# A change to a kernel

A Trainium2 kernel in raw Bass. Each change is traced through the code before it is run; then its result is given, and at the end why.

## The inputs

From the reference program:

~~~python
kernel_name = 'mk_adaln_d2_jaxref_r4_15f364'
~~~

The reference program's inputs, by name, type and shape:

~~~text
L0_attn_x: float32 [2, 1024, 512]
L0_attn_Wk: float32 [64, 512]
L0_attn_Wv: float32 [64, 512]
L0_attn_Wq: float32 [64, 512]
L0_attn_Wa_w: float32 [64, 512]
L0_attn_Wa_b: float32 [64]
L0_attn_lam: float32 [64]
L0_attn_norm_w: float32 [64]
L0_attn_Wo: float32 [512, 64]
L0_ffn_w_gate_up: float32 [4096, 512]
L0_ffn_w_proj: float32 [512, 2048]
L0_c: float32 [2, 512]
L0_wmod: float32 [512, 3072]
L1_attn_time_decay: float32 [512]
L1_attn_time_first: float32 [512]
L1_attn_time_mix_key: float32 [1, 1, 512]
L1_attn_time_mix_value: float32 [1, 1, 512]
L1_attn_time_mix_receptance: float32 [1, 1, 512]
L1_attn_Wk: float32 [512, 512]
L1_attn_Wv: float32 [512, 512]
L1_attn_Wr: float32 [512, 512]
L1_attn_Wo: float32 [512, 512]
L1_ffn_wq_gate: int32 [1408, 512]
L1_ffn_s_gate: float32 [1408]
L1_ffn_wq_up: int32 [1408, 512]
L1_ffn_s_up: float32 [1408]
L1_ffn_wq_down: int32 [512, 1408]
L1_ffn_s_down: float32 [512]
L1_c: float32 [2, 512]
L1_wmod: float32 [512, 3072]
~~~

## The kernel

This version passes the check below. Parts that the changes do not touch are left out, as marked.

~~~python
from contextlib import ExitStack
import concourse.bass as bass
from concourse import mybir
F32 = mybir.dt.float32
BF16 = mybir.dt.bfloat16
F16 = mybir.dt.float16
I32 = mybir.dt.int32
ALU = mybir.AluOpType
ACT = mybir.ActivationFunctionType
AX = mybir.AxisListType
P = 128
B, S, D = 2, 1024, 512
KD = D // P
NS = 64
TG = 512
# ... lines 16 to 18 left out
NT = B * S // P
NC = S // P
H0 = 2048
H1 = 1408
M0, M1 = H0 // P, H1 // P
GROUP = 64
MID = P // 2 - 1
REFINE = 5
# ... lines 27 to 33 left out
class Count:
    def __init__(self, eng, sem, start=0):
        self.eng, self.sem, self.start, self.n = eng, sem, start, 0
# ... lines 37 to 41 left out
    def link(self, ins):
        self.did(ins)
        self.settle()
def prime(eng, *sems):
# ... lines 46 to 51 stand in the diff
        return ctx.enter_context(nc.psum_tensor(name, shape, dt))
# ... lines 53 to 99 stand in the diff
    block = ctx.enter_context(nc.Block())
    @block.sync
    def _(sp):
# ... lines 103 to 116 stand in the diff
    @block.gpsimd
    def _(pool):
        params = [(lam[:], dram["lam"].partition_broadcast(P)), (keep["bab"][:], dram["wab"].partition_broadcast(P)),
                  (sdown[:], dram["sdown"].partition_broadcast(P)),
                  (keep["normw"][:], dram["normw"].rearrange("(p a) -> p a", a=1)),
                  (sgu[:, 0], dram["sgate"]),
                  (sgu[:, 1], dram["sup"]),
# ... lines 124 to 126 left out
        for dst, src in params:
            pool.dma_start(dst, src).then_inc(params_in, 16)
        nc.gpsimd.memset(ident[:], 0.0).then_inc(consts, 1)
        nc.gpsimd.memset(ones[:], 1.0).then_inc(consts, 1)
        nc.gpsimd.memset(groupmean[:], 1.0 / GROUP).then_inc(consts, 1)
        nc.gpsimd.memset(mask[:], 0.5).then_inc(consts, 1)
# ... lines 133 to 139 left out
        nc.gpsimd.affine_select(out=cum[:], in_=ones[:], compare_op=ALU.is_ge, fill=0.0, base=0,
                                pattern=[[1, P]], channel_multiplier=-1).then_inc(consts, 1)
        nc.gpsimd.affine_select(out=mask[:, 0:2], in_=mask[:, 0:2], compare_op=ALU.is_gt, fill=0.0, base=0,
                                pattern=[[0, 2], [1, P]], channel_multiplier=-1).then_inc(consts, 1)
        nc.gpsimd.affine_select(out=mask[:, 2], in_=mask[:, 2], compare_op=ALU.is_ge, fill=0.0, base=0,
                                pattern=[[1, P]], channel_multiplier=-1).then_inc(consts, 1)
        nc.gpsimd.affine_select(out=groupmean[:, 0:GROUP], in_=groupmean[:, 0:GROUP], compare_op=ALU.is_gt,
# ... lines 147 to 158 stand in the diff
        nc.scalar.activation(ctmp[:], cT[:], ACT.Tanh, scale=0.5).then_inc(c_tanh, 1)
        act.wait_ge(params_in, 16 * 9)
        nc.scalar.activation(lam[:], lam[:], ACT.Exp, scale=-1.0).then_inc(lam_exp, 1)
# ... lines 162 to 186 stand in the diff
                dst = ps[n_out % 2]
# ... lines 188 to 207 stand in the diff
        dve.wait_ge(c_tanh, 1)
        dve.wait_ge(c_in, 32)
        c.link(nc.vector.scalar_tensor_tensor(ctmp[:], ctmp[:], 1.0, cT[:], ALU.add, ALU.mult))
        nc.vector.tensor_scalar(csilu[:], ctmp[:], 0.5, None, ALU.mult).then_inc(c_silu, 1)
        dve.wait_ge(c_silu, 1)
        nc.vector.tensor_copy(cbc[:].rearrange("p l k b n -> p (l k b) n"),
# ... lines 214 to 217 left out
        nc.vector.reciprocal(lam[:], lam[:]).then_inc(lam_sig, 1)
        dve.wait_ge(lam_sig, 1)
        nc.vector.tensor_scalar(lam[:], lam[:], 1e-8, None, ALU.add).then_inc(lam_sig, 2)
        dve.wait_ge(lam_ln, 1)
        nc.vector.tensor_scalar(keep["loga4"][:], lam[:], 4.0, None, ALU.mult).then_inc(dve_steps, 1)
        c.n += 1
        dve.wait_ge(decay_exp, 1)
        c.did(nc.vector.tensor_scalar(keep["wdecay"][:], decay[:], -1.0, None, ALU.mult))
        dve.wait_ge(params_in, 16 * 9)
        dve.wait_ge(consts, 10)
# ... lines 228 to 235 stand in the diff
                if b is None:
                    kind = KIND[j]
                    dst = keep["modv"][:, la * 4 + kind].rearrange("p f b -> p (f b)")
                    one, scale = (1.0 if kind in (1, 3) else 0.0), (HS if kind >= 2 else 1.0)
                    nc.vector.tensor_scalar(dst, src[:, 0:KD * B], one, scale, ALU.add, ALU.mult).then_inc(mod_out, 1)
                else:
                    c.link(nc.vector.tensor_scalar(gsgn[:], src[:], 0.0, 2.0, ALU.is_ge, ALU.mult))
# ... lines 243 to 245 left out
                    last = nc.vector.scalar_tensor_tensor(gate, gsgn[:], -1.0, gmag[:], ALU.add, ALU.mult)
                    c.link(last)
                    if (la, j) == (1, 5):
                        last = nc.vector.scalar_tensor_tensor(gate, gate, 1.0 / NSCALE, sdown[:], ALU.mult, ALU.mult)
                    else:
                        last = nc.vector.tensor_scalar(gate, gate, {(0, 2): 1.0, (0, 5): 1.0 / NSCALE, (1, 2): 0.5}[la, j],
# ... lines 252 to 270 stand in the diff
    def pb(name, shape, dt=F32):
        return ctx.enter_context(nc.psum_tensor(name, shape, dt))
    def sem(name):
        return ctx.enter_context(nc.semaphore(name))
    x = sb("ln_x", [P, NJ, D])
# ... lines 276 to 283 left out
    z, la = sb("gate_z", [P, NJ, NS]), sb("log_alpha", [P, NJ, NS])
# ... lines 285 to 306 left out
    block = ctx.enter_context(nc.Block())
    @block.sync
    def _(sp):
        with sp.Fori(0, NG) as g:
            sp.wait_ge(t_full, g * KD + 1)
            sp.dma_start(x[:], dram["x"][bass.ds(g * TG, TG), :].rearrange("(j p) d -> p j d", p=P)).then_inc(x_in, 16)
    @block.vector
    def _(dve):
        prime(dve, tilde_ready, v_out, l_out)
        with dve.Fori(0, NG) as g:
# ... lines 317 to 325 left out
            nc.vector.tensor_scalar(var[:], mv[:, :, 1], EPS_LN, None, ALU.add).then_inc(var_ready, 1)
# ... lines 327 to 329 left out
            for j in range(NJ):
                nc.vector.tensor_scalar(xn[:, j], x[:, j], rstd[:, j:j + 1], nmr[:, j:j + 1],
                                        ALU.mult, ALU.add).then_inc(xn_ready, 1)
            dve.wait_ge(proj, g + 2)
            nc.vector.tensor_tensor(z[:], pp[:, :, 3 * NS:], keep["bab"][:].unsqueeze(1).broadcast_to([P, NJ, NS]),
                                    ALU.add).then_inc(z_ready, 1)
            nc.vector.tensor_copy(scan["v"][:, bass.ds(g * NJ, NJ)], pp[:, :, 2 * NS:3 * NS]).then_inc(v_out, 1)
# ... lines 337 to 344 left out
            nc.vector.scalar_tensor_tensor(la[:], z[:], 1.0, keep["loga4"][:].unsqueeze(1).broadcast_to([P, NJ, NS]),
                                           ALU.add, ALU.mult).then_inc(la_ready, 1)
            dve.wait_ge(la_ready, g + 1)
            dve.wait_ge(cum_ready, g + 1)
            nc.vector.tensor_tensor(lprev[:], pc, la[:], ALU.subtract).then_inc(lp_ready, 1)
# ... lines 350 to 356 left out
            nc.vector.tensor_tensor(qy[:], scan["kq"][:, bass.ds(g * NJ, NJ), 1], up[:], ALU.mult).then_inc(tilde_ready, 1)
# ... lines 358 to 360 left out
            nc.vector.tensor_reduce(scan["span"][:, bass.ds(2 * g, 1)], upin[:], AX.XY, ALU.max).then_inc(tilde_ready, 1)
            nc.vector.tensor_reduce(scan["span"][:, bass.ds(2 * g + 1, 1)], down[:], AX.XY, ALU.max).then_inc(tilde_ready, 1)
            for j in range(NJ):
                dve.wait_ge(l_full, g * NJ + j + 2)
                nc.vector.tensor_tensor(scan["LT"][:, bass.ds(g * NJ + j, 1)].rearrange("p o k t -> p (o k) t"),
                                        pl[j % 2][:, 0:3 * P].rearrange("p (k t) -> p k t", t=P),
                                        keep["mask"][:], ALU.mult).then_inc(l_out, 1)
        assert c.n == LN, c.n
    @block.gpsimd
    def _(pool):
        nc.gpsimd.memset(power[:], -0.5).then_inc(power_ready, 1)
        pool.wait_ge(power_ready, 1)
        with pool.Fori(0, NG) as g:
            pool.wait_ge(var_ready, g + 1)
            nc.gpsimd.tensor_tensor(rstd[:], var[:], power[:, 0:NJ], ALU.pow).then_inc(rstd_ready, 1)
            pool.wait_ge(norm_ready, g + 1)
            nc.gpsimd.tensor_tensor(inorm[:], norm[:], power[:].rearrange("p (j k) -> p j k", k=2), ALU.pow
                                    ).then_inc(inorm_ready, 1)
    @block.scalar
    def _(act):
        prime(act, bt_kept, kt_out, exps_ready)
        with act.Fori(0, NG) as g:
            b = g // GB
            for k in range(KD):
                act.wait_ge(t_full, g * KD + k + 2)
                if k == 0:
                    act.wait_ge(proj, g + 1)
                nc.scalar.activation(hT[:, k], pt[k % 2][:], ACT.Identity, scale=keep["modv"][:, 1, k, bass.ds(b, 1)],
                                     bias=keep["modv"][:, 0, k, bass.ds(b, 1)]).then_inc(h_ready, 1)
            act.wait_ge(v_out, g + 2)
            nc.scalar.activation(sq[:].rearrange("p j k d -> p j (k d)"), pp[:, :, 0:2 * NS],
                                 ACT.Square).then_inc(sq_ready, 1)
            act.wait_ge(z_ready, g + 1)
            nc.scalar.activation(z[:], z[:], ACT.Tanh, scale=0.5).then_inc(tanh_z, 1)
            act.wait_ge(la_ready, g + 1)
            nc.scalar.activation(scan["al"][:, bass.ds(g * NJ, NJ)], la[:], ACT.Exp).then_inc(alpha_ready, 1)
            act.wait_ge(cum_ready, g + 1)
            act.wait_ge(tilde_ready, g * 6 + 1)
            act.wait_ge(lp_ready, g + 1)
            nc.scalar.activation(up[:], pc, ACT.Exp)
            nc.scalar.activation(down[:], pc, ACT.Exp, scale=-1.0)
            nc.scalar.activation(eh[:, bass.ds(g * NJ, NJ)], pe_sum, ACT.Exp)
            nc.scalar.activation(upin[:], lprev[:], ACT.Exp).then_inc(exps_ready, 1)
            act.wait_ge(tilde_ready, g * 6 + 4 + 1)
            nc.scalar.activation(scan["bt"][:, bass.ds(g * NJ, NJ)], bt[:], ACT.Copy).then_inc(bt_kept, 1)
            for j in range(NJ):
                act.wait_ge(kt_full, g * NJ + j + 1)
                act.wait_ge(l_full, g * NJ + 1)
                nc.scalar.activation(scan["kqT"][:, bass.ds(g * NJ + j, 1)].rearrange("p o k t -> p (o k t)"),
                                     pt[j % 2][0:NS, 0:3 * P], ACT.Copy)
                nc.scalar.activation(btT[:, j], pt[j % 2][0:NS, 3 * P:], ACT.Copy).then_inc(kt_out, 1)
# ... lines 412 to 421 left out
    def _(pe):
        prime(pe, t_full, proj, l_full)
        with pe.Fori(0, NG) as g:
# ... lines 425 to 434 left out
            for j in range(NJ):
                for k in range(KD):
                    mm = nc.tensor.matmul(pp[:, j], hT[:, k, j * P:(j + 1) * P], keep["w4"][:, k, :],
                                          start=(k == 0), stop=(k == KD - 1))
            mm.then_inc(proj, 1)
            pe.wait_ge(la_ready, g + 1)
            pe.wait_ge(exps_ready, g + 1)
            nc.tensor.matmul(pc.rearrange("p j d -> p (j d)"), keep["cum"][:], la[:].rearrange("p j d -> p (j d)"),
                             start=True, stop=True)
            for j in range(NJ):
                mm = nc.tensor.matmul(pe_sum[:, j], la[:, j], keep["half"][:], start=True, stop=True)
            mm.then_inc(cum_ready, 1)
            pe.wait_ge(tilde_ready, g * 6 + 4 + 1)
            for j in range(NJ):
                if j >= 2:
                    pe.wait_ge(kt_out, g * NJ + j - 1 + 1)
                dst = pt[j % 2][0:NS, :]
                nc.tensor.matmul(dst[:, 0:P], kt[:, j, 0], keep["ident"][:], start=True, stop=True)
                nc.tensor.transpose(dst[:, P:2 * P], kt[:, j, 1], keep["ident"][:])
                nc.tensor.transpose(dst[:, 2 * P:3 * P], qy[:, j], keep["ident"][:])
                nc.tensor.transpose(dst[:, 3 * P:], bt[:, j], keep["ident"][:]).then_inc(kt_full, 1)
# ... lines 456 to 462 stand in the diff
        return ctx.enter_context(nc.psum_tensor(name, shape, dt))
    def sem(name):
        return ctx.enter_context(nc.semaphore(name))
    R = REFINE + 1
    state = [sb(f"state{b}", [NS, 2, NS]) for b in range(B)]
    kept = [sb(f"kept{b}", [NS, NS]) for b in range(B)]
    base = [sb(f"base{b}", [P, 2, NS]) for b in range(B)]
# ... lines 470 to 477 left out
    change, size = sb("change", [P, NT]), sb("size", [P, NT])
    okt, okp = sb("okt", [P, NT]), sb("okp", [P, 4])
    okrow = sb("okrow", [1, 4])
# ... lines 481 to 487 stand in the diff
    squared = [sem(f"squared{b}") for b in range(B)]
    gated = [sem(f"gated{b}") for b in range(B)]
    w_ready = [sem(f"w_ready{b}") for b in range(B)]
# ... lines 491 to 497 left out
    ok_steps, ok_t = sem("ok_steps"), sem("ok_t")
    lt = [sb(f"now_lt{b}", [P, 2, 3, P]) for b in range(B)]
    kqt = [sb(f"now_kqt{b}", [NS, 2, 3, P]) for b in range(B)]
# ... lines 501 to 506 stand in the diff
    @block.sync
    def _(sp):
        def load(n, p):
            for b in range(B):
# ... lines 511 to 527 stand in the diff
        c.did(nc.vector.tensor_copy(g1[:], eh[:, :, 1]))
        c.settle()
        for b in range(B):
            lo, hi = b * NC, (b + 1) * NC - 1
# ... lines 532 to 534 left out
        with dve.Fori(0, NC // 2) as i:
            for p in range(2):
                n = i * 2 + p
                for r in range(R):
                    for b in range(B):
                        t = n + b * NC
                        dve.wait_ge(resid[b], n * R + r + 1)
                        if r == 0:
                            nc.vector.tensor_tensor(base[b][:], tile(scan["v"], t).broadcast_to([P, 2, NS]), pr[b],
# ... lines 544 to 549 stand in the diff
                        dve.wait_ge(res_out[b], n * R + r + 2)
                        if r == 0:
                            dve.wait_ge(y_full[b], n + 1)
# ... lines 553 to 558 stand in the diff
                    nc.vector.tensor_tensor(dw[b][:], w[b][:, 0], w[b][:, 1], ALU.subtract).then_inc(dw_ready[b], 1)
                    dve.wait_ge(h_full[b], n + 1)
                    dve.wait_ge(kept_ready[b], n + 1)
                    nc.vector.scalar_tensor_tensor(state[b][:, 1 - p], ph[b], gh[:, bass.ds(t, 1)], kept[b][:],
                                                   ALU.mult, ALU.add).then_inc(h_out[b], 1)
        for b in range(B):
            dve.wait_ge(checked[b], NC + 1)
# ... lines 566 to 569 left out
        c.link(nc.vector.tensor_scalar(okp[:, 2:3], okp[:, 1:2], SPAN, None, ALU.is_le))
        c.link(nc.vector.tensor_tensor(okp[:, 3:4], okp[:, 0:1], okp[:, 2:3], ALU.mult))
        dve.wait_ge(ok_t, 1)
        c.link(nc.vector.tensor_reduce(okrow[:, 0:1], pf[0:1, :], AX.X, ALU.min))
        c.link(nc.vector.tensor_copy(keep["settled"][:], okrow[:, 0:1]))
    @block.scalar
# ... lines 576 to 581 stand in the diff
                n = i * 2 + p
                for b in range(B):
                    t = n + b * NC
                    act.wait_ge(h_out[b], n + 1)
                    nc.scalar.activation(kept[b][:], state[b][:, p], ACT.Copy, scale=g1[:, bass.ds(t, 1)]
                                         ).then_inc(kept_ready[b], 1)
                for r in range(R):
                    for b in range(B):
                        src = base[b] if r == 0 else res[b]
                        act.wait_ge(res_out[b], n * R + r + 2)
                        nc.scalar.activation(esq[b][:], src[:, 1], ACT.Square, accum_out=err[b][:]).then_inc(squared[b], 1)
# ... lines 593 to 598 stand in the diff
                    nc.scalar.activation(junk[b][:, 0], dw[b][:], ACT.Square, accum_out=change[:, bass.ds(t, 1)])
                    act.wait_ge(w_ready[b], n * R + R)
                    nc.scalar.activation(junk[b][:, 1], w[b][:, REFINE % 2], ACT.Square,
                                         accum_out=size[:, bass.ds(t, 1)]).then_inc(checked[b], 1)
                    act.wait_ge(y_full[b], n + 2)
                    nc.scalar.activation(tile(keep["y"], t).rearrange("p o d -> p (o d)"), py[b], ACT.Copy
                                         ).then_inc(y_out[b], 1)
    @block.tensor
    def _(pe):
# ... lines 608 to 610 left out
        with pe.Fori(0, NC // 2) as i:
            for p in range(2):
                n = i * 2 + p
                for r in range(R):
                    for b in range(B):
                        t = n + b * NC
                        if r == 0:
                            pe.wait_ge(h_out[b], n + 1)
                            pe.wait_ge(loaded[b][p], 48 * i + 48)
                            pe.wait_ge(res_out[b], n * R + 1)
                        else:
                            pe.wait_ge(w_ready[b], n * R + r)
                            pe.wait_ge(res_out[b], n * R + r + 1)
                        for kind in range(2):
                            if r == 0:
                                lhs, rhs = kqt[b][:, p, kind], state[b][:, p]
                            else:
# ... lines 628 to 633 stand in the diff
                    pe.wait_ge(w_ready[b], n * R + R)
                    nc.tensor.matmul(ph[b], bts[b][:, p], wf,
                                     start=True, stop=True).then_inc(h_full[b], 1)
                for b in range(B):
                    t = n + b * NC
# ... lines 639 to 645 left out
        nc.tensor.transpose(pf[0:1, :], okp[:, 3:4], keep["ident"][:]).then_inc(ok_t, 1)
def general_scan(nc, keep, scan, ctx):
    def sb(name, shape, dt=F32):
        return ctx.enter_context(nc.sbuf_tensor(name, shape, dt))
    def pb(name):
        return ctx.enter_context(nc.psum_tensor(name, [P, TG], F32))
    def sem(name):
        return ctx.enter_context(nc.semaphore(name))
    rows = sb("gs_rows", [P, 4, NS])
    cols = sb("gs_cols", [NS, 4, P])
    beta = sb("gs_beta", [NS, P])
    h = sb("gs_h", [NS, P])
    first = sb("gs_first", [NS, NT])
# ... lines 659 to 664 left out
        sem(n) for n in ("gs_started", "rows_ready", "cols_full", "cols_ready", "beta_ready"))
    h_ready, read_full, e_ready, err_full, gate_ready, w_ready, diag_ready, spread_full, decay_ready = (
        sem(n) for n in ("h_ready", "read_full", "e_ready", "err_full", "gate_ready", "gw_ready", "diag_ready",
                         "spread_full", "decay_ready"))
    y_full, y_out, back_full, back_out = (sem(n) for n in ("gy_full", "gy_out", "back_full", "back_out"))
    block = ctx.enter_context(nc.Block())
    @block.vector
    def _(dve):
        with dve.If(dve.value_load(keep["settled"][:]) == 0):
            nc.vector.memset(h[:], 0.0).then_inc(started, 1)
            for n in range(NT):
                nc.vector.memset(first[:, n:n + 1], 0.0 if n % NC == 0 else 1.0).then_inc(started, 1)
            dve.wait_ge(started, NT + 1)
            with dve.Fori(0, NT) as n:
                nc.vector.tensor_copy(rows[:, 0:2], scan["kq"][:, bass.ds(n, 1)].rearrange("p o k d -> p (o k) d"))
                nc.vector.tensor_copy(rows[:, 2:3], scan["al"][:, bass.ds(n, 1)])
                nc.vector.tensor_copy(rows[:, 3:4], scan["v"][:, bass.ds(n, 1)]).then_inc(rows_ready, 1)
                dve.wait_ge(cols_full, n + 1)
                nc.vector.tensor_copy(cols[:].rearrange("p k t -> p (k t)"), p_cols[0:NS, :]).then_inc(cols_ready, 1)
                dve.wait_ge(cols_ready, n + 1)
                nc.vector.tensor_scalar(beta[:], cols[:, 2], -0.5, 0.5, ALU.mult, ALU.add).then_inc(beta_ready, 1)
                nc.vector.tensor_scalar(h[:], h[:], first[:, bass.ds(n, 1)], None, ALU.mult).then_inc(h_ready, 1)
                dve.wait_ge(beta_ready, n * 2 + 1)
                nc.vector.tensor_tensor(beta[:], beta[:], cols[:, 0], ALU.mult).then_inc(beta_ready, 1)
                with dve.Fori(0, P) as t:
# ... lines 690 to 692 left out
                    nc.vector.tensor_scalar(e[:], p_read[0:NS, 0:2], -1.0, cols[:, 3, bass.ds(t, 1)],
                                            ALU.mult, ALU.add).then_inc(e_ready, 1)
# ... lines 695 to 699 left out
                    nc.vector.scalar_tensor_tensor(w[:], gate[:], 1.0, e[:, 0:1], ALU.add, ALU.mult).then_inc(w_ready, 1)
# ... lines 701 to 705 left out
                    nc.vector.scalar_tensor_tensor(h[:], p_spread[0:NS, 0:P], beta[:, bass.ds(t, 1)], decayed[:],
                                                   ALU.mult, ALU.add).then_inc(h_ready, 1)
# ... lines 708 to 714 left out
    def _(act):
        with act.If(act.value_load(keep["settled"][:]) == 0):
            with act.Fori(0, NT) as n:
                with act.Fori(0, P) as t:
                    act.wait_ge(err_full, n * P + t + 1)
                    nc.scalar.activation(gate[:], p_err[0:NS, 0:1], ACT.Tanh, scale=0.5 / SURPRISE).then_inc(gate_ready, 1)
    @block.tensor
    def _(pe):
        with pe.If(pe.value_load(keep["settled"][:]) == 0):
            ident, ones = keep["ident"], keep["ones"]
            with pe.Fori(0, NT) as n:
                pe.wait_ge(rows_ready, n + 1)
                for i in range(4):
                    mm = nc.tensor.matmul(p_cols[0:NS, i * P:(i + 1) * P], rows[:, i], ident[:], start=True, stop=True)
                mm.then_inc(cols_full, 1)
                with pe.Fori(0, P) as t:
                    s = n * P + t
                    pe.wait_ge(cols_ready, n + 1)
                    pe.wait_ge(h_ready, s + n + 1)
                    nc.tensor.matmul(p_read[:, 0:2], h[:], cols[:, 0:2, bass.ds(t, 1)].rearrange("p k o -> p (k o)"),
                                     start=True, stop=True).then_inc(read_full, 1)
                    pe.wait_ge(e_ready, s + 1)
                    nc.tensor.matmul(p_err[:, 0:1], e[:, 1:2].broadcast_to([NS, P]), e[:, 1:2],
                                     start=True, stop=True).then_inc(err_full, 1)
                    pe.wait_ge(diag_ready, s + 1)
                    nc.tensor.matmul(p_spread[:, 0:P], ones[0:NS, :], diag[:], start=True, stop=True
                                     ).then_inc(spread_full, 1)
                    pe.wait_ge(h_ready, s + n + 2)
                    nc.tensor.matmul(p_y[:, 0:1], h[:], cols[:, 1, bass.ds(t, 1)], start=True, stop=True
                                     ).then_inc(y_full, 1)
                pe.wait_ge(y_out, (n + 1) * P)
                nc.tensor.matmul(p_back[:, 0:NS], yT[:], ident[0:NS, 0:NS], start=True, stop=True).then_inc(back_full, 1)
def groups(nc, dram, keep, ctx):
    def sb(name, shape, dt=F32):
        return ctx.enter_context(nc.sbuf_tensor(name, shape, dt))
    def pb(name, shape, dt=F32):
        return ctx.enter_context(nc.psum_tensor(name, shape, dt))
    def sem(name):
        return ctx.enter_context(nc.semaphore(name))
# ... lines 754 to 761 left out
    w1 = sb("w_kvr", [P, 2, 3, KD, P])
# ... lines 763 to 787 left out
    steps = sem("g_steps")
# ... lines 789 to 796 left out
        sem(n) for n in ("e_in", "e_out", "f_in", "f_out", "r_out", "t2_ready", "run_ready", "den_ready", "rw_ready"))
# ... lines 798 to 802 left out
    T_LN = [1, 1 + KD, 1 + 2 * KD]
# ... lines 804 to 806 left out
    block = ctx.enter_context(nc.Block())
# ... lines 808 to 810 left out
    def _(sp):
        sp.sem_inc(out_done, 16)
        with sp.Fori(0, NG) as g:
            sp.wait_ge(out_done, g * 16 + 16)
            sp.dma_start(x[:], dram["x"][bass.ds(g * TG, TG), :].rearrange("(j p) d -> p j d", p=P)).then_inc(x_in, 16)
            for m in range(KD):
                sp.wait_ge(g_full, g * NG5 + (G_W + 2 * (m - 1) if m >= 2 else 0) + 1)
                sp.dma_start(w1[:, m % 2], dram["w1"][m]).then_inc(w1_in[m % 2], 16)
            sp.wait_ge(g_full, g * NG5 + G_W + 2 * KD + 1)
            sp.dma_start(wo, dram["wo1"].rearrange("(k p) n -> p k n", p=P)).then_inc(wo_in, 16)
            sp.wait_ge(x_done, (g + 1) * 4 * NJ)
            sp.dma_start(dram["out"][bass.ds(g * TG, TG), :].rearrange("(j p) d -> p j d", p=P), x[:]).then_inc(out_done, 16)
        sp.wait_ge(out_done, NG * 16 + 16)
    @block.vector
    def _(dve):
        prime(dve, run_ready, xm_ready, rw_ready, g_free, o_free)
        c0 = Count(dve, steps)
# ... lines 828 to 834 left out
        base = c0.n
        with dve.Fori(0, NG) as g:
# ... lines 837 to 856 left out
            def residual(first, n_done, gate, scale=None):
                for j in range(NJ):
# ... lines 859 to 861 left out
                    ins = nc.vector.scalar_tensor_tensor(t, po[(first + j) % 2][:], 1.0 if scale is None else scale[:, j:j + 1],
# ... lines 863 to 914 left out
                    nc.vector.scalar_tensor_tensor(xmix[:, i, k], delta[:, k], keep["mix"][:, i, k:k + 1],
                                                   hm[:, k, 0:TG], ALU.mult, ALU.add).then_inc(xm_ready, 1)
            for m in range(KD):
# ... lines 918 to 920 left out
                first = keep["first"][:, m:m + 1]
# ... lines 922 to 952 left out
    def _(pool):
# ... lines 954 to 1003 left out
    def _(act):
        prime(act, t_free)
        with act.Fori(0, NG) as g:
            b = g // GB
            def modulated(i, layer, kind, split):
# ... lines 1009 to 1016 left out
                for k in range(KD):
                    act.wait_ge(t_full, g * NT5 + T_LN[i] + k + 1)
                    src = pt[(T_LN[i] + k) % 2][:]
# ... lines 1020 to 1063 left out
    def _(pe):
        prime(pe, g_full)
        with pe.Fori(0, NG) as g:
# ... lines 1067 to 1075 left out
            def swiglu(layer, first_g, first_o, mt, wgu, wd):
                h0 = g * HID + (M0 if layer else 0)
                pe.wait_ge(lo_ready, (g * 2 + layer + 1) * KD)
                for m in range(mt):
                    u = first_g + m
                    reuse(pe, g_free, g, NG5, u)
                    for i in range(2):
                        for s in range(2):
                            for k in range(KD):
                                o = i * mt * P + m * P
                                mm = nc.tensor.matmul(pg[u % 2][:, i], wgu[:, k, o:o + P], h16[:, s, k],
                                                      start=(s == 0 and k == 0), stop=(s == 1 and k == KD - 1))
                    mm.then_inc(g_full, 1)
# ... lines 1089 to 1091 left out
                for j in range(NJ):
                    mm = nc.tensor.matmul(po[u % 2][:, j:j + 1], acc[:, j * P:(j + 1) * P], ones[:, 0:1],
                                          start=True, stop=True)
                mm.then_inc(o_full, 1)
                u += 1
                pe.wait_ge(o_free, g * NO5 + u + 1)
                for j in range(NJ):
                    mm = nc.tensor.matmul(po[u % 2][:, j * P:(j + 1) * P], ones[:], diag[:, j], start=True, stop=True)
                mm.then_inc(o_full, 1)
                u += 1
                for j in range(NJ):
                    reuse(pe, o_free, g, NO5, u + j)
                    for m in range(mt):
                        if j == 0:
                            pe.wait_ge(lo_out, h0 + m + 1)
                        for s in range(2):
                            mm = nc.tensor.matmul(po[(u + j) % 2][:], hid16[:, m, s, j * P:(j + 1) * P], wd[:, m, :],
                                                  start=(m == 0 and s == 0), stop=(m == mt - 1 and s == 1))
                    mm.then_inc(o_full, 1)
# ... lines 1111 to 1118 left out
                nc.tensor.matmul(po[(O_S1 + j) % 2][:], ynT[:, j * P:(j + 1) * P], keep["wo0"][:],
                                 start=True, stop=True).then_inc(o_full, 1)
# ... lines 1121 to 1123 left out
            for m in range(KD):
                u = G_W + 2 * m
                pe.wait_ge(w1_in[m % 2], (g * KD // 2 + m // 2 + 1) * 16)
                for i in range(3):
# ... lines 1128 to 1130 left out
                    dst = pg[(u + i // 2) % 2][:, i % 2]
                    for k in range(KD):
                        mm = nc.tensor.matmul(dst, w1[:, m % 2, i, k], xmix[:, i, k], start=(k == 0), stop=(k == KD - 1))
                    if i:
                        mm.then_inc(g_full, 1)
            pe.wait_ge(rw_ready, (g + 1) * KD + 1)
            pe.wait_ge(wo_in, g * 16 + 16)
            for j in range(NJ):
                reuse(pe, o_free, g, NO5, O_S8 + j)
                for k in range(KD):
                    mm = nc.tensor.matmul(po[(O_S8 + j) % 2][:], rw[:, k, j * P:(j + 1) * P], wo[:, k, :],
                                          start=(k == 0), stop=(k == KD - 1))
                mm.then_inc(o_full, 1)
# ... lines 1144 to 1150 stand in the diff
        def sb(name, shape, dt=F32):
            return whole.enter_context(nc.sbuf_tensor(name, shape, dt))
        keep = {
            "ident": sb("ident", [P, P]), "ones": sb("ones", [P, P]),
            "normw": sb("normw", [NS, 1]), "wo0": sb("wo0", [NS, D]),
# ... lines 1156 to 1168 stand in the diff
            scan = {"kqT": esb("kqT", [NS, NT, 3, P]), "LT": esb("LT", [P, NT, 3, P]), "bt": esb("bt", [P, NT, NS]),
                    "kq": esb("kq", [P, NT, 2, NS]), "al": esb("al", [P, NT, NS]), "v": esb("v", [P, NT, NS]),
                    "eh": esb("eh", [NS, NT, 2]), "span": esb("span", [P, 2 * NG])}
# ... lines 1172 to 1178 stand in the diff
            groups(nc, dram, keep, ctx)
def kernel(**inputs):
    import numpy as _np
# ... lines 1182 to 1184 left out
    a = {n: _np.asarray(v) for n, v in inputs.items()}
    kt = D // 128
    def by_tile(w):
# ... lines 1188 to 1198 stand in the diff
        "w1": _np.stack([by_tile(a[f"L1_attn_{n}"]) for n in ("Wk", "Wv", "Wr")], 2),
        "wo1": a["L1_attn_Wo"].T,
        "wgate1": a["L1_ffn_wq_gate"].T, "wup1": a["L1_ffn_wq_up"].T, "wdown1": a["L1_ffn_wq_down"].T,
# ... lines 1202 to 1204 left out
    dram, fed = {}, {}
    for name in _INS:
        v = _np.ascontiguousarray(arrays[name])
        fed[f"in_{name}"] = v
        dram[name] = nc.dram_tensor(f"in_{name}", v.shape, _mybir.dt.from_np(v.dtype), kind="ExternalInput").ap()
    dram["out"] = nc.dram_tensor("out_0", (B * S, D), F32, kind="ExternalOutput").ap()
# ... lines 1211 to 1213 left out
~~~

## The check

Each version is built for the chip and then run in the instruction-level simulator with its race detector on. The run must end, and the outputs must be finite and agree with the reference within bounds. A version can fail by a data race, a semaphore race, a deadlock, NaN or inf, wrong values, a read of memory that it has not written, or a refusal by the build. The simulator fills memory that was never written with NaN and refuses most reads of bytes that still belong to an earlier tile.

## Change 1, to the kernel above

~~~diff
--- before.py
+++ after.py
@@ -46,6 +46,7 @@
     for s in sems:
         eng.sem_inc(s, 1)
 def prepare(nc, dram, keep, ctx):
+    MS, CS = 4, 3
     def sb(name, shape, dt):
         return ctx.enter_context(nc.sbuf_tensor(name, shape, dt))
     def pb(name, shape, dt=F32):
@@ -53,47 +54,31 @@
     def sem(name):
         return ctx.enter_context(nc.semaphore(name))
     ident, ones, cum, half, mask = keep["ident"], keep["ones"], keep["cum"], keep["half"], keep["mask"]
-    groupmean = sb("groupmean", [P, P], BF16)
+    groupmean = keep["groupmean"]
     cT = sb("cT", [P, 2, KD, B], F32)
     csilu = sb("csilu", [P, 2, KD, B], F32)
     ctmp = sb("ctmp", [P, 2, KD, B], F32)
     cbc = sb("cbc", [P, 2, KD, B, P], F32)
-    wmod = sb("wmod", [P, 2, KD, D], F32)
+    wmod = sb("wmod", [P, MS, KD, D], F32)
     gmag = sb("gmag", [P, D], F32)
     gsgn = sb("gsgn", [P, D], F32)
     sdown = sb("sdown", [P, D], F32)
     lam = sb("lam", [P, NS], F32)
     sgu = sb("sgu", [P, 2, M1], F32)
     decay = sb("decay", [P, KD], F32)
-    wraw = sb("wraw", [P, 2, D], F32)
-    wb = sb("wb", [P, 2, D], BF16)
-    wabs = sb("wabs", [P, 2, D], BF16)
-    wsgn = sb("wsgn", [P, 2, D], BF16)
-    wscale = sb("wscale", [P, 2, D], BF16)
-    wkeep = sb("wkeep", [P, 2, D], BF16)
-    whash = sb("whash", [P, 2, D], BF16)
-    wdiff = sb("wdiff", [P, 2, D], BF16)
-    codes = sb("codes", [P, 2, H1], I32)
+    codes = sb("codes", [P, CS, H1], I32)
     ps = [pb(f"prep_ps{i}", [P, D]) for i in range(2)]
-    pm = [pb(f"mean_ps{i}", [P, D]) for i in range(2)]
     params_in, c_in = sem("params_in"), sem("c_in")
-    wmod_in = [sem(f"wmod_in{i}") for i in range(2)]
-    wraw_in = [sem(f"wraw_in{i}") for i in range(2)]
-    codes_in = [sem(f"codes_in{i}") for i in range(2)]
+    wmod_in = [sem(f"wmod_in{i}") for i in range(MS)]
+    codes_in = [sem(f"codes_in{i}") for i in range(CS)]
     kept_in = sem("kept_in")
     consts, gmean_ready = sem("consts"), sem("gmean_ready")
     c_tanh, c_silu = sem("c_tanh"), sem("c_silu")
     mod_ps, mod_out = sem("mod_ps"), sem("mod_out")
     lam_exp, lam_sig, lam_ln = sem("lam_exp"), sem("lam_sig"), sem("lam_ln")
-    w_cast, mean_ps, w_done, dve_steps, w_pool = (
-        sem("w_cast"), sem("mean_ps"), sem("w_done"), sem("dve_steps"), sem("w_pool"))
-    codes_out, decay_exp, w_scaled = sem("codes_out"), sem("decay_exp"), sem("w_scaled")
+    dve_steps, codes_out, decay_exp = sem("dve_steps"), sem("codes_out"), sem("decay_exp")
     sections = [(la, j) for la in range(2) for j in range(6)]
     KIND = {0: 0, 1: 1, 3: 2, 4: 3}
-    pieces = [(dram["wgu"][k * P:(k + 1) * P, o * D:(o + 1) * D], keep["wgu"][:, k, o * D:(o + 1) * D])
-              for k in range(KD) for o in range(2 * H0 // D)]
-    pieces += [(dram["wproj"][m * P:(m + 1) * P, :], keep["wproj"][:, m, :]) for m in range(M0)]
-    NPC = len(pieces)
     rows = [(dram[n][k * P:(k + 1) * P, :], keep["wgu1"][:, k, i * H1:(i + 1) * H1], H1)
             for i, n in enumerate(("wgate1", "wup1")) for k in range(KD)]
     rows += [(dram["wdown1"][m * P:(m + 1) * P, :], keep["wdown1"][:, m, :], D) for m in range(M1)]
@@ -103,14 +88,10 @@
         for la in range(2):
             sp.dma_start(cT[:, la], dram[f"c{la}"].rearrange("(k p) b -> p k b", p=P)).then_inc(c_in, 16)
         for n, (la, j) in enumerate(sections):
-            if n >= 2:
-                sp.wait_ge(mod_ps, (n - 2) + 1 + sum(jj in (2, 5) for _, jj in sections[:n - 1]))
-            sp.dma_start(wmod[:, n % 2], dram[f"wmod{la}"][:, j * D:(j + 1) * D]
-                         .rearrange("(k p) n -> p k n", p=P)).then_inc(wmod_in[n % 2], 16)
-        for n, (src, _, cols) in enumerate(rows):
-            if n >= 2:
-                sp.wait_ge(codes_out, n - 1)
-            sp.dma_start(codes[:, n % 2, 0:cols], src).then_inc(codes_in[n % 2], 16)
+            if n >= MS:
+                sp.wait_ge(mod_ps, (n - MS) + 1 + sum(jj in (2, 5) for _, jj in sections[:n - MS + 1]))
+            sp.dma_start(wmod[:, n % MS], dram[f"wmod{la}"][:, j * D:(j + 1) * D]
+                         .rearrange("(k p) n -> p k n", p=P)).then_inc(wmod_in[n % MS], 16)
         sp.dma_start(keep["w4"][:], dram["w4"].rearrange("(k p) n -> p k n", p=P)).then_inc(kept_in, 16)
         sp.dma_start(keep["wo0"][:], dram["wo0"]).then_inc(kept_in, 16)
         sp.wait_ge(kept_in, 32)
@@ -147,12 +128,6 @@
                                 fill=0.0, base=GROUP, pattern=[[0, GROUP]], channel_multiplier=-1).then_inc(gmean_ready, 1)
         nc.gpsimd.affine_select(out=groupmean[:, GROUP:P], in_=groupmean[:, GROUP:P], compare_op=ALU.is_ge,
                                 fill=0.0, base=-GROUP, pattern=[[0, GROUP]], channel_multiplier=1).then_inc(gmean_ready, 1)
-        for n, (_, dst) in enumerate(pieces):
-            i = n % 2
-            pool.wait_ge(w_scaled, n + 1)
-            nc.gpsimd.tensor_tensor(wdiff[:, i], whash[:, i], wb[:, i], ALU.subtract).then_inc(w_pool, 1)
-            pool.wait_ge(w_pool, n + 1)
-            nc.gpsimd.tensor_tensor(dst, wb[:, i], wdiff[:, i], ALU.add).then_inc(w_done, 1)
     @block.scalar
     def _(act):
         act.wait_ge(c_in, 32)
@@ -162,25 +137,16 @@
         nc.scalar.activation(decay[:], decay[:], ACT.Exp).then_inc(decay_exp, 1)
         act.wait_ge(lam_sig, 3)
         nc.scalar.activation(lam[:], lam[:], ACT.Ln).then_inc(lam_ln, 1)
-        for n, (src, _) in enumerate(pieces):
-            i = n % 2
-            if n >= 2:
-                act.wait_ge(w_cast, 3 * n - 3)
-            if n >= 2:
-                act.wait_ge(w_done, n - 1)
-            act.dma_start(wraw[:, i], src).then_inc(wraw_in[i], 16)
-            act.wait_ge(wraw_in[i], 16 * (n // 2 + 1))
-            nc.scalar.activation(wb[:, i], wraw[:, i], ACT.Copy).then_inc(w_cast, 1)
-            act.wait_ge(w_cast, 3 * n + 1)
-            nc.scalar.activation(wabs[:, i], wb[:, i], ACT.Abs).then_inc(w_cast, 1)
-            nc.scalar.activation(wsgn[:, i], wb[:, i], ACT.Sign).then_inc(w_cast, 1)
-        act.wait_ge(w_done, NPC)
+        for n, (src, _, cols) in enumerate(rows):
+            if n >= CS:
+                act.wait_ge(codes_out, n - CS + 1)
+            act.dma_start(codes[:, n % CS, 0:cols], src).then_inc(codes_in[n % CS], 16)
     @block.tensor
     def _(pe):
         pe.wait_ge(c_silu, 2)
         n_out = 0
         for n, (la, j) in enumerate(sections):
-            pe.wait_ge(wmod_in[n % 2], 16 * (n // 2 + 1))
+            pe.wait_ge(wmod_in[n % MS], 16 * (n // MS + 1))
             for b in ([None] if j in KIND else range(B)):
                 if n_out >= 2:
                     pe.wait_ge(mod_out, n_out - 1)
@@ -188,20 +154,15 @@
                 if b is None:
                     for f in range(KD):
                         for k in range(KD):
-                            mm = nc.tensor.matmul(dst[:, f * B:(f + 1) * B], wmod[:, n % 2, k, f * P:(f + 1) * P],
+                            mm = nc.tensor.matmul(dst[:, f * B:(f + 1) * B], wmod[:, n % MS, k, f * P:(f + 1) * P],
                                                   csilu[:, la, k, :], start=(k == 0), stop=(k == KD - 1))
                 else:
                     for k in range(KD):
-                        mm = nc.tensor.matmul(dst[:], cbc[:, la, k, b, :], wmod[:, n % 2, k, :],
+                        mm = nc.tensor.matmul(dst[:], cbc[:, la, k, b, :], wmod[:, n % MS, k, :],
                                               start=(k == 0), stop=(k == KD - 1))
                 mm.then_inc(mod_ps, 1)
                 n_out += 1
         pe.wait_ge(gmean_ready, 2)
-        for n in range(NPC):
-            pe.wait_ge(w_cast, 3 * n + 2)
-            if n >= 2:
-                pe.wait_ge(w_scaled, n - 1)
-            nc.tensor.matmul(pm[n % 2][:], groupmean[:], wabs[:, n % 2], start=True, stop=True).then_inc(mean_ps, 1)
     @block.vector
     def _(dve):
         c = Count(dve, dve_steps)
@@ -228,8 +189,14 @@
         c.did(nc.vector.tensor_scalar(cum[:], cum[:], half[:, 0:1], None, ALU.subtract))
         c.did(nc.vector.tensor_scalar(keep["sgate1"][:], sgu[:, 0], 0.5 / HS, None, ALU.mult))
         c.did(nc.vector.scalar_tensor_tensor(keep["sgu1"][:], sgu[:, 0], 0.5 / HS / HS, sgu[:, 1], ALU.mult, ALU.mult))
+        def convert(n):
+            _, dst, cols = rows[n]
+            dve.wait_ge(codes_in[n % CS], 16 * (n // CS + 1))
+            nc.vector.tensor_scalar(dst, codes[:, n % CS, 0:cols], 128.0, None, ALU.subtract).then_inc(codes_out, 1)
         n_out = 0
         for n, (la, j) in enumerate(sections):
+            for m in range(n * len(rows) // len(sections), (n + 1) * len(rows) // len(sections)):
+                convert(m)
             for b in ([None] if j in KIND else range(B)):
                 dve.wait_ge(mod_ps, n_out + 1)
                 src = ps[n_out % 2]
@@ -252,19 +219,6 @@
                                                        None, ALU.mult)
                     last.then_inc(mod_out, 1)
                 n_out += 1
-        for n, (_, dst, cols) in enumerate(rows):
-            dve.wait_ge(codes_in[n % 2], 16 * (n // 2 + 1))
-            nc.vector.tensor_scalar(dst, codes[:, n % 2, 0:cols], 128.0, None, ALU.subtract).then_inc(codes_out, 1)
-        for n in range(NPC):
-            i = n % 2
-            dve.wait_ge(mean_ps, n + 1)
-            c.link(nc.vector.tensor_scalar(wscale[:, i], pm[i][:], 1e-8, None, ALU.max))
-            c.link(nc.vector.scalar_tensor_tensor(wkeep[:, i], wscale[:, i], 257.0 / 512.0, wabs[:, i], ALU.mult, ALU.is_lt))
-            dve.wait_ge(w_cast, 3 * n + 3)
-            c.link(nc.vector.tensor_tensor(wkeep[:, i], wkeep[:, i], wsgn[:, i], ALU.mult))
-            if n >= 2:
-                dve.wait_ge(w_pool, n - 1)
-            nc.vector.tensor_tensor(whash[:, i], wkeep[:, i], wscale[:, i], ALU.mult).then_inc(w_scaled, 1)
 def scan_inputs(nc, dram, keep, scan, ctx):
     def sb(name, shape, dt=F32):
         return ctx.enter_context(nc.sbuf_tensor(name, shape, dt))
@@ -456,7 +410,7 @@
                 if j >= 1:
                     lmat(pe, g, j - 1)
             lmat(pe, g, NJ - 1)
-def surprise_scan(nc, keep, scan, ctx):
+def surprise_scan(nc, dram, keep, scan, ctx):
     def sb(name, shape, dt=F32):
         return ctx.enter_context(nc.sbuf_tensor(name, shape, dt))
     def pb(name, shape, dt=F32):
@@ -481,7 +435,6 @@
     pr = [pb(f"sc_r{b}", [P, TG])[:, 0:2 * NS].rearrange("p (k d) -> p k d", k=2) for b in range(B)]
     py = [pb(f"sc_y{b}", [P, TG])[:, 0:NS] for b in range(B)]
     ph = [pb(f"sc_h{b}", [P, TG])[0:NS, 0:NS] for b in range(B)]
-    pf = pb("sc_f", [P, TG])[:, 0:P]
     ready = sem("scan_ready")
     resid = [sem(f"resid{b}") for b in range(B)]
     res_out = [sem(f"res_out{b}") for b in range(B)]
@@ -501,6 +454,18 @@
     bts = [sb(f"now_bt{b}", [P, 2, NS]) for b in range(B)]
     loaded = [[sem(f"loaded{b}_{p}") for p in range(2)] for b in range(B)]
     eh = scan["eh"]
+    NPC = NC * R
+    assert NPC == dram["wt"].shape[0]
+    wraw = sb("wraw", [P, 2, D])
+    wb, wabs, wsgn, wscale, wkeep, whash, wdiff = (
+        sb(n, [P, 2, D], BF16) for n in ("wb", "wabs", "wsgn", "wscale", "wkeep", "whash", "wdiff"))
+    pm = pb("mean_ps", [P, D])
+    pf = pm[:, 0:P]
+    wraw_in = [sem(f"wraw_in{i}") for i in range(2)]
+    w_cast, mean_full, mean_taken, w_steps, w_scaled, w_pool, w_done = (
+        sem(n) for n in ("w_cast", "mean_full", "mean_taken", "w_steps", "w_scaled", "w_pool", "w_done"))
+    def piece(i, p, r):
+        return i * (2 * R) + (p * R + r)
     block = ctx.enter_context(nc.Block())
     def tile(ap, n):
         return ap[:, bass.ds(n, 1)]
@@ -511,17 +476,45 @@
                 t = n + b * NC
                 for dst, src in ((kqt[b], "kqT"), (lt[b], "LT"), (bts[b], "bt")):
                     sp.dma_start(dst[:, p:p + 1], tile(scan[src], t)).then_inc(loaded[b][p], 16)
+        def load_piece(i, p, r):
+            q = piece(i, p, r)
+            sp.wait_ge(w_cast, q * 3 + 1)
+            sp.dma_start(wraw[:, r % 2], dram["wt"][(bass.ds(q + 2, 1))].rearrange("o p n -> p (o n)")
+                         ).then_inc(wraw_in[r % 2], 16)
         load(0, 0)
+        for q in range(2):
+            sp.dma_start(wraw[:, q], dram["wt"][q]).then_inc(wraw_in[q], 16)
         load(1, 1)
         with sp.Fori(0, NC // 2 - 1) as i:
             for p in range(2):
+                for r in range(R):
+                    load_piece(i, p, r)
                 for b in range(B):
                     sp.wait_ge(y_full[b], 2 * i + p + 2)
                 load(2 * i + p + 2, p)
+        for q in range(NPC - 2 * R, NPC - 2):
+            load_piece(0, 0, q)
+        sp.wait_ge(w_cast, 3 * NPC - 5)
+        sp.dma_start(wraw[:, 0], dram["wt"][0]).then_inc(wraw_in[0], 16)
+        sp.wait_ge(wraw_in[0], 16 * (NPC // 2 + 1))
+    @block.gpsimd
+    def _(pool):
+        prime(pool, w_done)
+        with pool.Fori(0, NC // 2) as i:
+            for p in range(2):
+                for r in range(R):
+                    q, s = piece(i, p, r), r % 2
+                    pool.wait_ge(w_scaled, q + 1)
+                    nc.gpsimd.tensor_tensor(wdiff[:, s], whash[:, s], wb[:, s], ALU.subtract).then_inc(w_pool, 1)
+                    pool.wait_ge(w_pool, q + 3)
+                    nc.gpsimd.tensor_tensor(keep["wt"][:, bass.ds(q, 1)].rearrange("p o n -> p (o n)"),
+                                            wb[:, s], wdiff[:, s], ALU.add).then_inc(w_done, 1)
     @block.vector
     def _(dve):
+        dve.sem_inc(w_pool, 2)
         for b in range(B):
             prime(dve, h_out[b], res_out[b])
+        prime(dve, mean_taken)
         c = Count(dve, ready)
         for b in range(B):
             c.did(nc.vector.memset(state[b][:], 0.0))
@@ -544,6 +537,9 @@
                                                     ALU.subtract).then_inc(res_out[b], 1)
                         else:
                             nc.vector.tensor_tensor(res[b][:], base[b][:], pr[b], ALU.subtract).then_inc(res_out[b], 1)
+                    q, s = piece(i, p, r), r % 2
+                    dve.wait_ge(mean_full, q + 1)
+                    nc.vector.tensor_scalar(wscale[:, s], pm[:], 1e-8, None, ALU.max).then_inc(mean_taken, 1)
                     for b in range(B):
                         src = base[b] if r == 0 else res[b]
                         dve.wait_ge(gated[b], n * R + r + 1)
@@ -553,6 +549,15 @@
                             dve.wait_ge(checked[b], n + 1)
                         nc.vector.scalar_tensor_tensor(w[b][:, r % 2], src[:, 0], sur[b][:], src[:, 0],
                                                        ALU.mult, ALU.add).then_inc(w_ready[b], 1)
+                    dve.wait_ge(mean_taken, q + 2)
+                    nc.vector.scalar_tensor_tensor(wkeep[:, s], wscale[:, s], 257.0 / 512.0, wabs[:, s],
+                                                   ALU.mult, ALU.is_lt).then_inc(w_steps, 1)
+                    dve.wait_ge(w_cast, q * 3 + 3)
+                    dve.wait_ge(w_steps, q * 2 + 1)
+                    nc.vector.tensor_tensor(wkeep[:, s], wkeep[:, s], wsgn[:, s], ALU.mult).then_inc(w_steps, 1)
+                    dve.wait_ge(w_pool, q + 1)
+                    dve.wait_ge(w_steps, q * 2 + 2)
+                    nc.vector.tensor_tensor(whash[:, s], wkeep[:, s], wscale[:, s], ALU.mult).then_inc(w_scaled, 1)
                 for b in range(B):
                     t = n + b * NC
                     dve.wait_ge(w_ready[b], n * R + R)
@@ -576,6 +581,13 @@
     def _(act):
         for b in range(B):
             prime(act, checked[b], y_out[b])
+        def cast(s, steps):
+            nc.scalar.activation(wb[:, s], wraw[:, s], ACT.Copy).then_inc(w_cast, 1)
+            act.wait_ge(w_cast, steps + 1)
+            nc.scalar.activation(wabs[:, s], wb[:, s], ACT.Abs).then_inc(w_cast, 1)
+            nc.scalar.activation(wsgn[:, s], wb[:, s], ACT.Sign).then_inc(w_cast, 1)
+        act.wait_ge(wraw_in[0], 16)
+        cast(0, 0)
         act.wait_ge(ready, 6)
         with act.Fori(0, NC // 2) as i:
             for p in range(2):
@@ -593,6 +605,10 @@
                     for b in range(B):
                         act.wait_ge(squared[b], n * R + r + 1)
                         nc.scalar.activation(sur[b][:], err[b][:], ACT.Tanh, scale=0.5 / SURPRISE).then_inc(gated[b], 1)
+                    q, s = piece(i, p, r), (r + 1) % 2
+                    act.wait_ge(w_done, q + 1)
+                    act.wait_ge(wraw_in[s], (i * R + (p * R + r + 1) // 2) * 16 + 16)
+                    cast(s, q * 3 + 3)
                 for b in range(B):
                     t = n + b * NC
                     act.wait_ge(dw_ready[b], n + 1)
@@ -628,6 +644,11 @@
                                 lhs, rhs = lt[b][:, p, kind], w[b][:, (r - 1) % 2]
                             mm = nc.tensor.matmul(pr[b][:, kind], lhs, rhs, start=True, stop=True)
                         mm.then_inc(resid[b], 1)
+                    q = piece(i, p, r)
+                    pe.wait_ge(w_cast, q * 3 + 2)
+                    pe.wait_ge(mean_taken, q + 1)
+                    nc.tensor.matmul(pm[:], keep["groupmean"][:], wabs[:, r % 2], start=True, stop=True
+                                     ).then_inc(mean_full, 1)
                 for b in range(B):
                     t = n + b * NC
                     wf = w[b][:, REFINE % 2]
@@ -1144,7 +1165,7 @@
             feature_major(2)
             swiglu(1, G_F1, O_F1, M1, keep["wgu1"], keep["wdown1"])
 STEPS = 89
-_INS = ["x", "w4", "lam", "wab", "normw", "wo0", "wgu", "wproj", "c0", "wmod0", "decay", "first", "mix", "w1", "wo1",
+_INS = ["x", "w4", "lam", "wab", "normw", "wo0", "wt", "c0", "wmod0", "decay", "first", "mix", "w1", "wo1",
         "wgate1", "sgate", "wup1", "sup", "wdown1", "sdown", "c1", "wmod1"]
 def build(nc, dram):
     with ExitStack() as whole:
@@ -1156,13 +1177,16 @@
             "sgate1": sb("sgate1", [P, M1]), "sgu1": sb("sgu1", [P, M1]), "wdecay": sb("wdecay", [P, KD]),
             "first": sb("first", [P, KD]), "mix": sb("mix", [P, 3, KD]), "modv": sb("modv", [P, 8, KD, B]),
             "gates": sb("gates", [P, 4, B, D]), "y": sb("y", [P, NT, NS]), "settled": sb("settled", [1, 1], I32),
-            "wgu": sb("wgu", [P, KD, 2 * H0], BF16), "wproj": sb("wproj", [P, M0, D], BF16),
+            "wt": sb("wt", [P, KD * 2 * H0 // D + M0, D], BF16),
             "wgu1": sb("wgu1", [P, KD, 2 * H1], F16), "wdown1": sb("wdown1", [P, M1, D], F16),
         }
+        split = KD * 2 * H0 // D
+        keep["wgu"] = keep["wt"][:, 0:split].rearrange("p (k o) n -> p k (o n)", k=KD)
+        keep["wproj"] = keep["wt"][:, split:]
         with ExitStack() as early:
             def esb(name, shape, dt=F32):
                 return early.enter_context(nc.sbuf_tensor(name, shape, dt))
-            keep.update({"cum": esb("cum", [P, P]), "half": esb("half", [P, 2]), "mask": esb("mask", [P, 3, P]),
+            keep.update({"groupmean": esb("groupmean", [P, P], BF16), "cum": esb("cum", [P, P]), "half": esb("half", [P, 2]), "mask": esb("mask", [P, 3, P]),
                          "bab": esb("bab", [P, NS]), "loga4": esb("loga4", [P, NS]), "w4": esb("w4", [P, KD, 4 * NS])})
             with ExitStack() as ctx:
                 prepare(nc, dram, keep, ctx)
@@ -1172,7 +1196,7 @@
             with ExitStack() as ctx:
                 scan_inputs(nc, dram, keep, scan, ctx)
             with ExitStack() as ctx:
-                surprise_scan(nc, keep, scan, ctx)
+                surprise_scan(nc, dram, keep, scan, ctx)
             with ExitStack() as ctx:
                 general_scan(nc, keep, scan, ctx)
         with ExitStack() as ctx:
@@ -1188,11 +1212,13 @@
         return w.reshape(kt, 128, kt, 128).transpose(0, 3, 2, 1)
     def columns(v):
         return _np.moveaxis(v.reshape(*v.shape[:-1], -1, 128), -1, 0)
+    def pieces(w):
+        return w.reshape(-1, 128, w.shape[1] // D, D).transpose(0, 2, 1, 3).reshape(-1, 128, D)
     arrays = {
         "x": a["L0_attn_x"].reshape(B * S, D),
         "w4": _np.concatenate([a["L0_attn_Wk"], a["L0_attn_Wq"], a["L0_attn_Wv"], a["L0_attn_Wa_w"]], 0).T,
         "lam": a["L0_attn_lam"], "wab": a["L0_attn_Wa_b"], "normw": a["L0_attn_norm_w"], "wo0": a["L0_attn_Wo"].T,
-        "wgu": a["L0_ffn_w_gate_up"].T, "wproj": a["L0_ffn_w_proj"].T,
+        "wt": _np.concatenate([pieces(a["L0_ffn_w_gate_up"].T), pieces(a["L0_ffn_w_proj"].T)], 0),
         "c0": a["L0_c"].T, "wmod0": a["L0_wmod"], "c1": a["L1_c"].T, "wmod1": a["L1_wmod"],
         "decay": columns(a["L1_attn_time_decay"]), "first": columns(a["L1_attn_time_first"]),
         "mix": columns(_np.stack([a[f"L1_attn_time_mix_{n}"].reshape(D) for n in ("key", "value", "receptance")])),
~~~

### Trace

1. Hunks in order.
- `prepare` setup: `MS, CS = 4, 3`; `wmod` grows to 4 slots and `codes` to 3; `groupmean` moves to `keep`; the ternary weight buffers, their semaphores and the `pm` banks go.
- sync: `wmod` reuse is by `MS`, and the `codes` loads leave.
- gpsimd: the piece loop leaves. scalar: the piece loop is replaced by `codes` loads.
- tensor: `n % MS`; the mean matmuls leave. vector: `convert` is spread among the sections; the piece loop leaves.
- `surprise_scan`: new weight buffers, one bank `pm` with `pf` as a view of it, new semaphores, a gpsimd block, and piece steps on all engines.
- `build` and host: `wt` replaces `wgu` and `wproj`, which become views; `wt` is repacked in DRAM.

2. `wmod` reuse: does `(n - MS) + 1 + sum(...sections[:n - MS + 1])` count every output of section n-4? At n=4 it is 1 + gates in {0} = 1, the one output of section 0. At n=6 it is 3 + 1 (section 2 is a gate) = 4 outputs. At n=11 it is 8 + gates among sections 0..7 (2 and 5) = 10. Each equals the outputs through section n-4. PE waits `16 * (n // MS + 1)` with one load per slot in flight, so it closes.

3. `codes`: there are 8 + 11 = 19 rows. ACT at n=3 waits `codes_out` >= 1 and at n=18 waits 16, which is row 15, the same slot. `convert` ranges run from 0 to 12*19//12 = 19, so every row is converted once. Does a cycle arise? ACT starts the loads after `lam_sig` 3, which DVE raises before the sections, and DVE converts in row order. No cycle. Each load is waited for by DVE, so none outlives the block.

4. Repacking: `w_gate_up.T` is (512, 4096); `reshape(-1, 128, 8, 512)` then `transpose(0, 2, 1, 3)` gives index k*8+o. The view `"p (k o) n -> p k (o n)"` reads the same. `wproj` gives 16 further pieces. 32 + 16 = 48 = `NC * R` = 8*6, so the assert holds.

5. `wraw` loads: pieces 0 and 1 are loaded up front. In the Fori i runs 0..2, q 0..35, so pieces 2..37 load; the tail q=36..45 loads 38..47. `load_piece(0, 0, q)` gives `piece` = q and slot q % 2, right because R = 6 is even. Each waits `w_cast` >= 3q+1, the Copy of piece q that frees that slot. The last wait, 3*48-5 = 139 = 3*46+1, frees slot 0 for a dummy load. ACT at q=47 waits `wraw_in[0]` >= (18 + 12//2)*16 + 16 = 400; slot 0 receives 24 + 1 = 25 loads = 400. SP waits 16*25 too. At q=0 ACT waits `wraw_in[1]` >= 16; at q=23 (i=1, p=1, r=5), slot 0, >= 208 = 13 loads, which is piece 24. A slot never has two loads in flight, so the Trainium skill's warning on two DMAs sharing one semaphore is met.

6. Cast reuse. At step q ACT casts piece q+1 over the slot of q-1 after `w_done` >= q+1. With the prime, that means pieces 0..q-1 are finished by Pool. Pool's finish follows `w_scaled`, which follows DVE's reads of `wabs` and `wsgn` and, through `mean_full`, PE's read of `wabs`. `wb` is read last by Pool itself. The dummy cast at q=47 overwrites slot 0, piece 46, after `w_done` >= 48; Pool still uses slot 1. It closes.

7. `w_pool`: DVE adds 2, Pool adds 1 per piece. Can a wait be met by the wrong increments? Pool at q waits q+3 = 2 + (q+1), which is everything possible by then. DVE at q waits q+1, hence q-1 diffs, pieces 0..q-2, which frees `whash` slot q % 2. Pool's first increment follows `w_scaled`, which follows DVE's `sem_inc`, so the order of the two sources is fixed.

8. `pm`: PE at q waits `mean_taken` >= q+1; primed, this is q reads, so the previous mean is out of the bank. DVE waits `mean_full` >= q+1, then `mean_taken` >= q+2 before reading `wscale`. `w_steps` goes 2q+1, 2q+2 before each dependent read. The last `pf` transpose uses `okp[:, 3:4]`, which DVE writes after its last `pm` read; PE's wait ahead of it is in left-out lines that are unchanged. The banks are 2+2+2+1 = 7, as before.

9. Is there a cycle between scan and pieces? At step q, DVE after `res_out` waits the mean of q, which needs the cast of q, issued by ACT at step q-1. That cast needs `w_done` >= q, pieces through q-2, finished by DVE at step q-2. ACT raises `gated` before its cast of step q, so DVE reaches `w_ready` first. SP: before waiting `y_full` for chunk 0 it has issued pieces through 7. ACT casts piece 6 at q=5 and 7 at q=6; piece 8 is needed at q=7, after chunk 0's `y_full`. SP's waits on casts 0..5 are met inside chunk 0. In chunk 1 it waits casts 6..11, met in steps 5..10. At the tail q=45 waits cast 45, met at step 44. No cycle.

10. Operands: Pool touches only SBUF; the mean matmul is bf16 by bf16 into one fp32 bank; `wscale` reads one PSUM operand. `groupmean` is written in `prepare` and stays in `early`, which encloses the scan. Pool's last `wt` writes are read in `groups`, later blocks; scan results such as `LT` already cross blocks with no explicit final wait.

11. Space, bytes per partition. `keep`: 23984 + 49152 + 22528 + 11264 = 106928. `early`: 6920. `scan`: 24576*2 + 4096*3 + 8192 + 160 = 69792. Sum 183640. In `prepare`, 113848 + about 75.7K is safe. In `surprise_scan` the printed old buffers add 16096 and the new ones 4096 + 7*2048 = 18432, making 218168 before lines 470 to 477, where `res`, `w`, `junk`, `esq` and `dw` add perhaps 4 KiB. That is about 222.5K. The Trainium skill gives 224 KiB active (229376) and about 208 KiB (212992) after the descriptor scratch, so under the smaller limit it does not fit.

12. Which limit does the passing code show? `scan_inputs` held 106928 + 6664 + 69792 = 183384, plus `x` 8192, `hT` 8192, `z` and `la` 2048, `sq` 2048, four exp buffers 4096, `kt` 2048, `qy` and `bt` 2048, `btT` 2048: 214104 without `xn`, about 222.3K with `xn`. Several shapes are inferred, and aliasing is unseen. Taken as named, that already exceeds 212992 and passed, so the usable space is probably larger, and the new peak is about the same. This is the one point left open.

13. Weighing: every count, slot and order traced closes. The riskiest new access is the cast over `wb`, closed by `act.wait_ge(w_done, q + 1)`. The remaining risk is a build refusal for SBUF space in `surprise_scan`. The forecast is a pass.

Verdict before the run: it passes the check (chance of passing: 77 in 100).

### Result

The version was refused by the build.

~~~text
AssertionError: ran out of SBUF while allocating tensor wsgn (dt.bfloat16[128, 2, 512]); need 2048B, have 352B (base=228992, top=229344)
  line 1199, in build: surprise_scan(nc, dram, keep, scan, ctx)
  line 460, in surprise_scan: wb, wabs, wsgn, wscale, wkeep, whash, wdiff = (
  line 461, in <genexpr>: sb(n, [P, 2, D], BF16) for n in ("wb", "wabs", "wsgn", "wscale", "wkeep", "whash", "wdiff"))
  line 415, in sb: return ctx.enter_context(nc.sbuf_tensor(name, shape, dt))
~~~

## Trying a fix

The allocator stopped at `wsgn`, which needs 2048 bytes per partition with base 228992 and top 229344, so 352 were left. `wraw` takes 4096 and `wb` and `wabs` take 2048 each, so 220800 bytes were in use before `wraw`. The line that makes seven bf16 buffers asks for 14336 more after it, ending at 239232, which is 9888 over the top. Step 11 underestimated the left-out buffers. A repair has to supply 9888 bytes without dropping the overlap. `keep["w4"]` is exactly 4096 bytes and no printed line reads it after `scan_inputs`, so `wraw` can view it. After the mean matmul, each of `wkeep`, `whash` and `wdiff` only replaces its predecessor, so all three can live in the slot of `wabs`. Together that frees 10240. Smaller slots alone would add new waits.

~~~diff
--- before.py
+++ after.py
@@ -457,7 +457,7 @@
     NPC = NC * R
     assert NPC == dram["wt"].shape[0]
-    wraw = sb("wraw", [P, 2, D])
-    wb, wabs, wsgn, wscale, wkeep, whash, wdiff = (
-        sb(n, [P, 2, D], BF16) for n in ("wb", "wabs", "wsgn", "wscale", "wkeep", "whash", "wdiff"))
+    wraw = keep["w4"][:].rearrange("p (s k) n -> p s (k n)", s=2)
+    wb, wabs, wsgn, wscale = (
+        sb(n, [P, 2, D], BF16) for n in ("wb", "wabs", "wsgn", "wscale"))
     pm = pb("mean_ps", [P, D])
     pf = pm[:, 0:P]
@@ -506,8 +506,8 @@
                     q, s = piece(i, p, r), r % 2
                     pool.wait_ge(w_scaled, q + 1)
-                    nc.gpsimd.tensor_tensor(wdiff[:, s], whash[:, s], wb[:, s], ALU.subtract).then_inc(w_pool, 1)
+                    nc.gpsimd.tensor_tensor(wabs[:, s], wabs[:, s], wb[:, s], ALU.subtract).then_inc(w_pool, 1)
                     pool.wait_ge(w_pool, q + 3)
                     nc.gpsimd.tensor_tensor(keep["wt"][:, bass.ds(q, 1)].rearrange("p o n -> p (o n)"),
-                                            wb[:, s], wdiff[:, s], ALU.add).then_inc(w_done, 1)
+                                            wb[:, s], wabs[:, s], ALU.add).then_inc(w_done, 1)
     @block.vector
     def _(dve):
@@ -551,12 +551,12 @@
                                                        ALU.mult, ALU.add).then_inc(w_ready[b], 1)
                     dve.wait_ge(mean_taken, q + 2)
-                    nc.vector.scalar_tensor_tensor(wkeep[:, s], wscale[:, s], 257.0 / 512.0, wabs[:, s],
+                    nc.vector.scalar_tensor_tensor(wabs[:, s], wscale[:, s], 257.0 / 512.0, wabs[:, s],
                                                    ALU.mult, ALU.is_lt).then_inc(w_steps, 1)
                     dve.wait_ge(w_cast, q * 3 + 3)
                     dve.wait_ge(w_steps, q * 2 + 1)
-                    nc.vector.tensor_tensor(wkeep[:, s], wkeep[:, s], wsgn[:, s], ALU.mult).then_inc(w_steps, 1)
+                    nc.vector.tensor_tensor(wabs[:, s], wabs[:, s], wsgn[:, s], ALU.mult).then_inc(w_steps, 1)
                     dve.wait_ge(w_pool, q + 1)
                     dve.wait_ge(w_steps, q * 2 + 2)
-                    nc.vector.tensor_tensor(whash[:, s], wkeep[:, s], wscale[:, s], ALU.mult).then_inc(w_scaled, 1)
+                    nc.vector.tensor_tensor(wabs[:, s], wabs[:, s], wscale[:, s], ALU.mult).then_inc(w_scaled, 1)
                 for b in range(B):
                     t = n + b * NC
~~~

The four remaining buffers take 8192 bytes above 220800 and end at 228992, under 229344. The first write in place follows `mean_full`, hence PE's read of `wabs`; later ones follow `w_steps`, `w_scaled` and `w_pool`. ACT recasts a slot only after `w_done` shows Pool's last read. The risks are a left-out reader of `w4` and a second fault in the piece schedule or the scan semaphores that the allocation refusal hid. The traced counts close, so a pass is likelier. Chance of passing: 80 in 100.

The patched version passed the check.

The run confirms that the patched buffers fit and that their sharing passes the race detector; the patched version was not run on a chip. The patch cures the fault for the check, with no wait added and no part of the change given up. `dve.wait_ge(w_pool, q + 1)` is redundant, before the patch and after it: ACT casts piece q only after `w_done` shows pieces through q-2 finished, and DVE has already waited for that cast. "Step 11 underestimated the left-out buffers" was a guess: 21064 B were unexplained, and a 16 KiB scratch likely accounts for most.

## Why change 1 failed

SBUF tensors that are live together must fit the space that the allocator has. Before the change the weight buffers were opened in `prepare` and released before the 69792 B of `scan` existed, so the two never added up. The change opens them in `surprise_scan`, on top of `scan`. The space they need can come from tensors already dead there, from values that replace one another, or from smaller buffers.

On a chip. The build refuses this version, so no program exists and nothing reaches a chip.

The trace in hindsight. Step 11 had the answer: its printed floor of 218168 B, before any left-out tensor, already exceeds the 212992 B that the Trainium skill's SBUF page leaves after the 16 KiB scratch. It even concluded "under the smaller limit it does not fit". Its "about 75.7K" for `prepare` was a miscount: `M1` is 11, and the printed shapes sum to 64552 B, which does not change that stage's fit.

Step 12 then set that limit aside: "the usable space is probably larger". It rested on a `scan_inputs` total built from inferred shapes for `hT`, `xn`, `sq` and others; the printed tensors there were only `x`, `z` and `la`. Since that stage passed, the excess speaks against the inferences or the no-aliasing assumption rather than against the limit. "The new peak is about the same" fell with it, and step 13 forecast a pass over an unresolved excess.

The allocator's `top` may look like the larger limit, but the tensors before `wraw` print only 199736 B while the base there stood 21064 B higher. That agrees with a reserved scratch of 16384 B plus 4680 B of left-out tensors, near the 4 KiB that step 11 allowed; the split is likely, not shown.

To carry over. When a change moves buffers out of an early scope into one that overlaps larger live tensors, add the printed bytes and compare that floor with the SBUF size left after the 16 KiB scratch. A guessed total for another stage that passed is evidence against the guess, not against the limit.
